# A change to a kernel

A Trainium2 kernel in raw Bass. Each change is traced through the code before it is run; then its result is given, and at the end why.

## The inputs

From the reference program:

~~~python
kernel_name = 'mk_gnn_ffn_d2_gnn_r32_6003b8'
~~~

The reference program's inputs, by name, type and shape:

~~~text
x: float32 [3125, 256]
src: int32 [53125]
dst: int32 [53125]
edge_type_8: int32 [53125]
edge_weight: float32 [53125]
node_type_4: int32 [3125]
L0_gnn_weight: float32 [5, 256, 256]
L0_gnn_w_ih: float32 [768, 256]
L0_gnn_w_hh: float32 [768, 256]
L0_gnn_b_ih: float32 [768]
L0_gnn_b_hh: float32 [768]
L0_ffn_router_w1: float32 [256, 128]
L0_ffn_router_b1: float32 [128]
L0_ffn_router_w2: float32 [128, 6]
L0_ffn_router_b2: float32 [6]
L0_ffn_expert_w1: float32 [6, 256, 256]
L0_ffn_expert_b1: float32 [6, 256]
L0_ffn_expert_w2: float32 [6, 256, 256]
L0_ffn_expert_b2: float32 [6, 256]
L0_ffn_expert_w3: float32 [6, 256, 256]
L0_ffn_expert_b3: float32 [6, 256]
L1_gnn_k_linears: float32 [4, 256, 256]
L1_gnn_q_linears: float32 [4, 256, 256]
L1_gnn_v_linears: float32 [4, 256, 256]
L1_gnn_a_linears: float32 [4, 256, 256]
L1_gnn_relation_att: float32 [8, 4, 64, 64]
L1_gnn_relation_msg: float32 [8, 4, 64, 64]
L1_gnn_relation_pri: float32 [8, 4]
L1_gnn_skip: float32 [4]
L1_ffn_gate_w: float32 [256, 8]
L1_ffn_gate_b: float32 [8]
L1_ffn_w1: float32 [8, 256, 1024]
L1_ffn_b1: float32 [8, 1024]
L1_ffn_w2: float32 [8, 1024, 256]
L1_ffn_b2: float32 [8, 256]
~~~

## The kernel

This version passes the check below. Parts that the changes do not touch are left out, as marked.

~~~python
from contextlib import ExitStack
import concourse.bass as bass
from concourse import mybir
ALU = mybir.AluOpType
ACT = mybir.ActivationFunctionType
AX = mybir.AxisListType
F32 = mybir.dt.float32
I32 = mybir.dt.int32
U32 = mybir.dt.uint32
N, D, E = 3125, 256, 53125
TP, NT, GT = 125, 25, 5
P = 128
FH = D // P
ET = -(-E // P)
EC = -(-ET // P)
NPAD = 3200
QUADS, BT, BEHIND = 8, 16, 6
# ... lines 18 to 27 stand in the diff
QROWS = N + 2 * TP
AGGC = 3264
DUMP = 3400
assert ET == ITERS * 4 * QUADS and ET == EB * BT and NT == NG * GT and AGGC >= N + P and QROWS > N + P and DUMP > PAD_DST
# ... lines 32 to 35 left out
ST, SG = 4, 8
SE = ST * P
VS = ET // ST
# ... lines 39 to 47 left out
ZERO_COLS = ((VB, COLS),) + tuple((c * CH, (c + 1) * CH) for c in range(NCH))
# ... lines 49 to 52 left out
def wait_own(eng, s, sem, value):
    eng.wait_ge(sem, value)
    eng.sem_inc(s.passed, 1)
def load_columns(nc, eng_type, row, at, count, top):
    _, values = nc.values_load_multi_w_load_instructions(row[0:1, bass.ds(at, count)], engines=(eng_type,), min_val=0, max_val=top,
                                                         skip_runtime_bounds_check_because="windows() takes them from sorted destinations below N and limits the last")
    return values
# ... lines 60 to 63 left out
    s.sb = lambda name, shape, dt=F32: ctx.enter_context(nc.sbuf_tensor(name, shape, dt))
    s.open_sems = []
    def sem(name):
        s.open_sems.append(nc.alloc_semaphore(name=name))
        return s.open_sems[-1]
    s.sem = sem
# ... lines 70 to 72 left out
    s.ident = s.sb("ident", [P, P])
# ... lines 74 to 78 left out
    s.base = s.sb("base", [1, EC * P], I32)
    s.last = s.sb("last", [1, EC * P], I32)
    s.stats_all = s.sb("stats", [P, NT, 6])
    s.stats = s.stats_all[0:TP]
    s.mv_all = s.sb("mv", [P, NT, 2])
    s.mv = s.mv_all[0:TP]
    s.rstd_all = s.sb("rstd", [P, NT])
    s.rstd = s.rstd_all[0:TP]
    s.is_type = s.sb("is_type", [TP, NT, TYPES])
    s.skip_type = s.sb("skip_type", [TP, NT, TYPES])
    s.eps = s.sb("eps", [P, 1])
    s.zero = s.sb("zero", [P, 1])
    s.bank = [ctx.enter_context(nc.psum_tensor(f"bank{i}", [P, 512], F32)) for i in range(8)]
# ... lines 92 to 97 left out
def phase_norm_to_T(nc, s, hT, tag, load=None, keep=None):
    with ExitStack() as ctx:
        slots = 2 * GT if keep else GT
        xn = ctx.enter_context(nc.sbuf_tensor(tag + "_xn", [TP, slots, D], F32))
        std = ctx.enter_context(nc.sbuf_tensor(tag + "_std", [TP, NT], F32))
        done, root, inverse = s.sem(tag + "_stats"), s.sem(tag + "_root"), s.sem(tag + "_inverse")
        clear, normed, turned, copied = s.sem(tag + "_clear"), s.sem(tag + "_normed"), s.sem(tag + "_turned"), s.sem(tag + "_copied")
        kept = [s.sem(f"{tag}_kept{n}") for n in range(2)] if keep else None
        block = ctx.enter_context(nc.Block())
# ... lines 107 to 123 left out
            def measure(c):
                for t in range(c * GT, (c + 1) * GT):
                    dve.bn_stats(s.stats[:, t, :], s.x[:, t, :]).then_inc(done, 1)
                for k, t in enumerate(range(c * GT, (c + 1) * GT)):
                    dve.wait_ge(done, c * 2 * GT + k + 1)
                    dve.bn_aggr(s.mv[:, t, :], s.stats[:, t, :]).then_inc(done, 1)
# ... lines 130 to 155 left out
            def deviation(c):
                group = slice(c * GT, (c + 1) * GT)
                act.wait_ge(done, (c + 1) * 2 * GT)
                act.activation(std[:, group], s.mv[:, group, 1], ACT.Sqrt, bias=s.eps[0:TP, :]).then_inc(root, 1)
# ... lines 160 to 169 left out
        def sb(name, shape, dt=F32):
            return ctx.enter_context(nc.sbuf_tensor(name, shape, dt))
# ... lines 172 to 175 left out
        w_in = sb("w_in", [P, LAYERS, FH, 3 * D])
# ... lines 177 to 183 left out
        junk = scratch[:, 0:2 * SE].rearrange("p (k n) -> p k n", k=2)
# ... lines 185 to 192 left out
        def take(n):
            room[0] += n
            return early[:, room[0] - n:room[0]]
# ... lines 196 to 202 left out
        lead, ones = take(P), take(P)
        corner, quarter, below = sb("corner", [P, EC + 1]), sb("quarter", [P, EC]), sb("below", [P, NCH])
        below_all, steps = sb("below_all", [1, NCH]), sb("steps", [1, 2, VS // SG + 1])
# ... lines 206 to 210 left out
        stats, mv, std, rstd = s.stats_all, s.mv_all, s.rstd_all, s.rstd_all
# ... lines 212 to 221 left out
        made, converted, led, keyed, key_t, addressed = (s.sem("e_" + n) for n in ("made", "converted", "led", "keyed", "key_t", "addressed"))
        keyed_at, ended = s.sem("e_keyed_at"), s.sem("e_ended")
        zero_need, counted, summed, needed, picked = (s.sem("e_" + n) for n in ("zero_need", "counted", "summed", "needed", "picked"))
# ... lines 225 to 229 left out
        x_in, w_loaded = s.sem("g_x_in"), s.sem("g_w_loaded")
# ... lines 231 to 233 left out
        done, root, inverse, normed = s.sem("g_stats"), s.sem("g_root"), s.sem("g_inverse"), s.sem("g_normed")
# ... lines 235 to 240 left out
        turned, turned_left = s.sem("g_turned"), s.sem("g_turned_left")
        norm_t, norm_left = s.sem("g_norm_t"), s.sem("g_norm_left")
        back_in = [s.sem(f"g_back_in{c}") for c in range(NCH)]
        block = ctx.enter_context(nc.Block())
# ... lines 245 to 841 left out
def phase_router(nc, s, xT, gate, weights):
    EX, EP = 6, 8
    with ExitStack() as ctx:
        def sb(name, shape, dt=F32):
            return ctx.enter_context(nc.sbuf_tensor(name, shape, dt))
        w1, b1, w2, b2, w_in = weights
        rh = sb("rh", [P, GT * TP])
        logits, probs, top, top_i, top_f = sb("logits", [TP, NT, EP]), sb("probs", [TP, NT, EP]), sb("top", [TP, NT, EP]), sb("top_i", [TP, NT, EP], U32), sb("top_f", [TP, NT, EP])
        one = [sb(f"r_one{n}", [TP, NT]) for n in range(4)]
        pick = sb("r_pick", [TP, NT, EP])
        hid, relu, lg, taken, v, e_done = (s.sem("r_" + n) for n in ("hid", "relu", "lg", "taken", "v", "exp"))
        block = ctx.enter_context(nc.Block())
# ... lines 854 to 883 left out
            def step(ins, alone=True):
                n[0] += 1
                ins.then_inc(v, 1)
                if alone:
                    dve.wait_ge(v, n[0])
            def side(ins):
                step(ins, alone=False)
# ... lines 891 to 930 left out
def phase_experts(nc, s, xT, gate, weights):
# ... lines 932 to 934 left out
    with ExitStack() as ctx:
        def sb(name, shape, dt=F32):
            return ctx.enter_context(nc.sbuf_tensor(name, shape, dt))
        w, b, b3, w_in = weights
        h1, h2 = sb("eh1", [P, 2, FH, CH]), sb("eh2", [P, 2, FH, CH])
        gate_now = sb("gate_now", [TP, GT, 8])
        mm, ev, om, oa, biased, gc = (s.sem("f_" + n) for n in ("mm", "ev", "om", "oa", "biased", "gc"))
        block = ctx.enter_context(nc.Block())
# ... lines 943 to 948 left out
            if e >= 2:
                order += [("o", e - 2, k) for k in range(GT)]
        hidden = [g for g in order if g[0] == "h"]
# ... lines 952 to 957 stand in the diff
            with pe.Fori(0, NT // GT) as c:
                nh = no = 0
                for g in order:
                    if g[0] == "h":
                        _, layer, e, m, q = g
                        at, n = cuts[q]
# ... lines 964 to 966 left out
                        for f in range(FH):
                            rhs = xT[:, f, bass.ds(c * CH + at, n)] if layer == 0 else h1[:, e % 2, f, at:at + n]
# ... lines 969 to 982 left out
        def _(act):
            act.wait_ge(w_in, 16 * (3 * EX + 3))
            act.sem_inc(ev, HB)
            with act.Fori(0, NT // GT) as c:
                for n, (_, layer, e, m, q) in enumerate(hidden):
                    at, size = cuts[q]
                    act.wait_ge(mm, c * NH + n + 1)
                    to = (h1 if layer == 0 else h2)[:, e % 2, m, at:at + size]
                    act.activation(to, s.bank[n % HB][:, 0:size], ACT.Relu, bias=b[layer][:, e * FH + m:e * FH + m + 1]).then_inc(ev, 1)
        @block.vector
        def _(dve):
            dve.sem_inc(oa, OB)
            dve.wait_ge(w_in, 16 * (3 * EX + 3))
            with dve.Fori(0, NT // GT) as c:
                wait_own(dve, s, oa, c * NO + OB)
                dve.tensor_copy(gate_now[:, :, :], gate[:, bass.ds(c * GT, GT), :]).then_inc(gc, 1)
                wait_own(dve, s, gc, c + 1)
                for no, (_, e, k) in enumerate(outs):
                    to = s.x[:, bass.ds(c * GT + k, 1), :].rearrange("p t n -> p (t n)")
                    if no >= GT:
                        dve.wait_ge(oa, c * NO + (no - GT + 1 + OB))
                    dve.scalar_tensor_tensor(out=to, in0=b3[:, e, :], scalar=gate_now[:, k, e:e + 1], in1=to, op0=ALU.mult, op1=ALU.add).then_inc(biased, 1)
                    dve.wait_ge(om, c * NO + no + 1)
# ... lines 1006 to 1011 stand in the diff
        gate = ctx.enter_context(nc.sbuf_tensor("gate", [TP, NT, 8], F32))
        def sb(name, shape):
            return ctx.enter_context(nc.sbuf_tensor(name, shape, F32))
# ... lines 1015 to 1019 left out
        r_in, w_in = s.sem("r_w_in"), s.sem("f_w_in")
        def load(sp):
# ... lines 1022 to 1024 left out
            sp.dma_start(rb2[:, :], a["L0_ffn_router_b2"].rearrange("(o e) -> o e", o=1).broadcast_to([TP, EX])).then_inc(r_in, 16)
            for n in (1, 2, 3):
                for e in range(EX):
                    sp.dma_start(w[n - 1][:, e], a[f"L0_ffn_expert_w{n}"][e].rearrange("(f p) n -> p f n", p=P)).then_inc(w_in, 16)
# ... lines 1029 to 1187 stand in the diff
            return ctx.enter_context(nc.sbuf_tensor("c_" + name, shape, dt))
        rows = sb("rows", [P, QUADS, 4, 2 * D])
        idx = sb("idx", [P, QUADS * 4], I32)
        q_win = sb("q_win", [P, 8, D])
        sel, selT = sb("sel", [P, QUADS, 4, P]), sb("selT", [P, 2, 4, P])
        prod, msg = sb("prod", [P, 2, 4, D]), sb("msg", [P, 2, 4, D])
        score, alpha = sb("score", [P, 2, BT * HEADS]), sb("alpha", [P, 2, BT * HEADS])
        key = sb("key", [BT * HEADS, 2, P])
        same, pen = sb("same", [BT * HEADS, P + 1]), sb("pen", [BT * HEADS, P + 1])
        fwd, seg, shifted, ex, total = (sb(n, [BT * HEADS, P]) for n in ("fwd", "seg", "shifted", "ex", "total"))
        share = sb("share", [P, BT * HEADS])
        names = ("up", "zeroed", "idx_ready", "sel_ready", "turned", "selT_ready", "q_done", "prod_done", "red_done", "score_t", "s_step",
                 "ex_done", "alpha_t", "alpha_ready", "msg_done", "agg_done", "win_done", "w_step", "stat_step", "share_done")
        (up, zeroed, idx_ready, sel_ready, turned, selT_ready, q_done, prod_done, red_done, score_t, s_step,
# ... lines 1202 to 1206 left out
        block = ctx.enter_context(nc.Block())
# ... lines 1208 to 1227 left out
        def _(pool):
            def gather(j, u, part):
# ... lines 1230 to 1233 left out
                for k in range(4):
                    pool.indirect_dma_start(out=rows[:, u, k, :], out_offset=None, in_=kv_dram,
                                            in_offset=bass.IndirectOffsetOnAxis(ap=idx[:, u * 4 + k:u * 4 + k + 1], axis=0)).then_inc(row_in[u], 16)
# ... lines 1237 to 1321 left out
        def _(dve):
# ... lines 1323 to 1326 left out
            def weigh(j, u):
                slot, k = (u - BEHIND) % QUADS, (u - BEHIND) // 4
# ... lines 1329 to 1335 left out
            def multiply(j, u):
# ... lines 1337 to 1348 left out
            def shift(j, u):
# ... lines 1350 to 1355 left out
                dve.tensor_scalar(pen[:, :], same[:, :], 1.0, BIG, ALU.subtract, ALU.mult).then_inc(s_step, 1)
# ... lines 1357 to 1363 left out
                dve.tensor_tensor(shifted[:, :], sc, seg[:, :], ALU.subtract).then_inc(s_step, 1)
# ... lines 1365 to 1372 left out
            def divide(j, u):
                k = u // 4 - 1
                n = BT * HEADS
                wait(dve, alpha_t, j * 2 + (k + 1))
                dve.reciprocal(share[:, :], s_bank[:, P + n:P + 2 * n]).then_inc(share_done, 1)
                wait(dve, share_done, j * 2 + (k + 1))
                dve.tensor_tensor(alpha[:, k % 2, :], s_bank[:, P:P + n], share[:, :], ALU.mult).then_inc(alpha_ready, 1)
            def step(j, u, part):
                if has_next(u, part):
                    if u == QUADS - 1:
                        select(j + 1, 0)
                    else:
# ... lines 1385 to 1392 stand in the diff
                    if u % 4 == 0:
# ... lines 1394 to 1399 stand in the diff
            dve.memset(aggT[:, :, :], 0.0).then_inc(up, 1)
            dve.wait_ge(up, 3)
            every_step(dve, step)
        @block.tensor
        def _(pe):
            def turn(j, u):
                wait(pe, sel_ready, j * QUADS + (u + 1))
                wait(pe, selT_ready, j * QUADS + u)
                for k in range(4):
                    i = pe.transpose(t_bank[:, k * P:(k + 1) * P], sel[:, u, k, :], s.ident[:, :])
                i.then_inc(turned, 1)
            def spread_queries(j, u):
                wait(pe, selT_ready, j * QUADS + (u + 1))
                for h in range(2):
                    wait(pe, prod_done, j * (QUADS * 2) + (2 * u + h - 3))
                    for k in range(2 * h, 2 * h + 2):
                        slot = (u * 4 + k) % 8
                        wait(pe, q_in[slot], j * (4 * 16) + (u // 2 + 1) * 16)
                        i = pe.matmul(q_bank[(2 * u + h) % 4][:, k % 2 * D:(k % 2 + 1) * D], selT[:, u % 2, k, :], q_win[:, slot, :], start=True, stop=True)
                    i.then_inc(q_done, 1)
            def gather_messages(j, u):
                slot = (u - BEHIND) % QUADS
                wait(pe, msg_done, j * QUADS + (u - BEHIND + 1))
                for h in range(2):
                    wait(pe, win_done, j * (QUADS * 2) + (2 * (u - BEHIND) + h - 1))
                    for k in range(2):
                        for f in range(FH):
                            at = (2 * k + f) * P
# ... lines 1428 to 1454 left out
def phase_borders(nc, s, a, edge_cols, stat, stat_dram, agg_dram, wa, wa_in):
    ENTS = 2 * ET
    FULL_C, REST = ENTS // P, ENTS % P
    with ExitStack() as ctx:
        def sb(name, shape, dt=F32):
            return ctx.enter_context(nc.sbuf_tensor("b_" + name, shape, dt))
# ... lines 1461 to 1465 left out
        summed = sb("summed", [P, FH, ENTS])
        rows = sb("rows", [P, FULL_C + 1, D])
        here, after, dump = (sb(n, [P, FULL_C + 1]) for n in ("here", "after", "dump"))
        to = sb("to", [P, FULL_C + 1], I32)
        stat_out, st_in, keys_in, here_in, made, v, e_done, spread, turned, left, placed = (
            s.sem("b_" + n) for n in ("stat_out", "st_in", "keys_in", "here_in", "made", "v", "e_done", "spread", "turned", "left", "placed"))
        marks = {}
        block = ctx.enter_context(nc.Block())
        @block.sync
        def _(sp):
            sp.dma_start(stat_dram.rearrange("h (t z) -> (h t) z", t=BT), stat[:, :, :].rearrange("p b z -> p (b z)")).then_inc(stat_out, 16)
            sp.dma_start(keys[:, :], s.ends_dram[0:ENTS].rearrange("(o e) -> o e", o=1).broadcast_to([P, ENTS])).then_inc(keys_in, 16)
            sp.wait_ge(stat_out, 16)
            sp.dma_start(st[:, :, :, :].rearrange("h t b z -> h (t b z)"), stat_dram).then_inc(st_in, 16)
            for t in range(TYPES):
                sp.dma_start(wa[:, :, t, :], a["L1_gnn_a_linears"][t].rearrange("(f p) n -> p f n", p=P)).then_inc(wa_in, 16)
# ... lines 1482 to 1484 left out
            def step(ins):
                n[0] += 1
                ins.then_inc(v, 1)
                dve.wait_ge(v, n[0])
            def side(ins):
                n[0] += 1
                ins.then_inc(v, 1)
# ... lines 1492 to 1589 left out
        rows = ctx.enter_context(nc.sbuf_tensor("a_rows", [TP, NT, D], F32))
        staged, mm, added, turned = (s.sem("a_" + n) for n in ("staged", "mm", "added", "turned"))
        rows_in = s.sem("a_rows_in")
        block = ctx.enter_context(nc.Block())
        @block.sync
        def _(sp):
            by_tile = agg_dram[0:N].rearrange("(t p) n -> p t n", p=TP)
            sp.dma_start(rows[0:SPRAY], by_tile[0:SPRAY]).then_inc(rows_in, 16)
            sp.dma_start(rows[SPRAY:TP], by_tile[SPRAY:TP]).then_inc(rows_in, 16)
# ... lines 1599 to 1620 left out
            def turn(i):
                if i >= 3:
                    pe.wait_ge(staged, i - 2)
                for f in range(FH):
                    mm_ = pe.transpose(s.bank[5 + i % 3][:, f * TP:(f + 1) * TP], rows[:, i, f * P:(f + 1) * P], s.ident[0:TP, 0:TP])
                mm_.then_inc(turned, 1)
# ... lines 1627 to 1643 left out
    q_dram = nc.dram_tensor("q_dram", [QROWS, D], F32, kind="Internal").ap()
# ... lines 1645 to 1649 left out
        def sb(name, shape):
            return ctx.enter_context(nc.sbuf_tensor(name, shape, F32))
# ... lines 1652 to 1664 left out
        def sb(name, shape, dt=F32):
            return ctx.enter_context(nc.sbuf_tensor("z_" + name, shape, dt))
        xT = sb("xT", [P, FH, NPAD])
        wg, bg = sb("wg", [P, FH, MX]), sb("bg", [TP, MX])
        x_tile = sb("x_tile", [P, GT, FH, TP])
        probs, spread, hot, count, before = (sb(n, [TP, NT, MX]) for n in ("probs", "spread", "hot", "count", "before"))
        top, top_i = sb("top", [TP, NT, 8]), sb("top_i", [TP, NT, 8], U32)
        best, pos, kept, far, red = (sb(n, [TP, NT]) for n in ("best", "pos", "kept", "far", "red"))
        upto, ones = sb("upto", [TP, TP]), sb("ones", [TP, TP])
        zero_row, zero_seq = sb("zero_row", [P, D]), sb("zero_seq", [TP, NT])
        w_in = s.sem("z_w_in")
# ... lines 1676 to 1680 left out
        staged, lg, taken, v, e_done, made, p, zeroed, z_up = (s.sem("z_" + n) for n in ("staged", "lg", "taken", "v", "e_done", "made", "p", "zeroed", "z_up"))
        marks = {}
        block = ctx.enter_context(nc.Block())
        @block.gpsimd
        def _(pool):
            pool.memset(ones[:, :], 1.0).then_inc(made, 1)
            pool.memset(upto[:, :], 1.0).then_inc(made, 1)
            pool.wait_ge(made, 2)
            pool.affine_select(out=upto[:, :], in_=upto[:, :], compare_op=ALU.is_ge, fill=0.0, base=0, pattern=[[1, TP]], channel_multiplier=-1).then_inc(made, 1)
            pool.memset(zero_row[:, :], 0.0).then_inc(z_up, 1)
        @block.sync
        def _(sp):
            sp.wait_ge(z_up, 1)
            sp.dma_start(buf_dram.rearrange("(p r) f -> p r f", p=P), zero_row[:, :].rearrange("p (o f) -> p o f", o=1).broadcast_to([P, BUF // P, D])).then_inc(zeroed, 16)
            sp.wait_ge(zeroed, 16)
# ... lines 1696 to 1698 left out
            def step(ins, alone=True):
                n[0] += 1
                ins.then_inc(v, 1)
                if alone:
                    dve.wait_ge(v, n[0])
            def side(ins):
                step(ins, alone=False)
# ... lines 1706 to 1780 left out
        xn = ctx.enter_context(nc.sbuf_tensor("xn", [TP, NT, D], F32))
        normed, sent = s.sem("i_normed"), s.sem("i_sent")
        block = ctx.enter_context(nc.Block())
        @block.vector
        def _(dve):
            for t in range(NT):
                dve.tensor_scalar(xn[:, t, :], s.x[:, t, :], s.mv[:, t, 0:1], s.rstd[:, t:t + 1], ALU.subtract, ALU.mult).then_inc(normed, 1)
        @block.gpsimd
        def _(pool):
            for t in range(NT):
                pool.wait_ge(normed, t + 1)
                pool.indirect_dma_start(out=buf_dram, out_offset=bass.IndirectOffsetOnAxis(ap=slot_in[:, t:t + 1], axis=0), in_=xn[:, t, :],
                                        in_offset=None, bounds_check=MX * CAP - 1, oob_is_err=False).then_inc(sent, 16)
            pool.wait_ge(sent, 16 * NT)
# ... lines 1795 to 1805 left out
        def sb(name, shape, dt=F32):
            return ctx.enter_context(nc.sbuf_tensor("x_" + name, shape, dt))
        w1, w2, b1, b2, in1, in2, b_in = weights
        rows, rowsT = sb("rows", [P, 2, RT, D]), sb("rowsT", [P, 2, FH, CAP])
        hid, y = sb("hid", [P, 2, HM, CAP]), sb("y", [P, 2, RT, D])
        turned, te, hm, he, ym, ye = (s.sem("x_" + n) for n in ("turned", "te", "hm", "he", "ym", "ye"))
        stored = [s.sem(f"x_stored{k}") for k in range(2)]
        block = ctx.enter_context(nc.Block())
        PAIRS = MX // 2
# ... lines 1815 to 1821 left out
            def store(e, k):
                sp.wait_ge(ye, e * RT + (RT + 2))
                sp.dma_start(y_dram[bass.ds(e * CAP, WHOLE * P), :].rearrange("(r p) f -> p r f", p=P), y[:, k, 0:WHOLE, :]).then_inc(stored[k], 16)
                sp.dma_start(y_dram[bass.ds(e * CAP + WHOLE * P, REST), :], y[0:REST, k, WHOLE, :]).then_inc(stored[k], 16)
# ... lines 1826 to 1900 left out
def phase_combine(nc, s, y_dram, slot_out, keep, out):
    with ExitStack() as ctx:
        def sb(name, shape):
            return ctx.enter_context(nc.sbuf_tensor("o_" + name, shape, F32))
        rows = sb("rows", [TP, NT, D])
# ... lines 1906 to 1908 left out
        block = ctx.enter_context(nc.Block())
# ... lines 1910 to 1912 left out
        def _(pool):
            for t in range(NT):
                pool.indirect_dma_start(out=rows[:, t, :], out_offset=None, in_=y_dram,
                                        in_offset=bass.IndirectOffsetOnAxis(ap=slot_out[:, t:t + 1], axis=0)).then_inc(row_in[t // GT], 16)
        @block.vector
        def _(dve):
            n = [0]
            def step(ins, alone=True):
                n[0] += 1
                ins.then_inc(v, 1)
                if alone:
                    dve.wait_ge(v, n[0])
            def side(ins):
                step(ins, alone=False)
            def joined():
                dve.wait_ge(v, n[0])
            for c in range(NT // GT):
                group = slice(c * GT, (c + 1) * GT)
# ... lines 1931 to 1943 left out
        def _(act):
            for t in range(NT):
                act.wait_ge(row_in[t // GT], 16 * GT)
                act.activation(rows[:, t, :], rows[:, t, :], ACT.Copy, scale=keep[:, t:t + 1]).then_inc(kept, 1)
        @block.sync
        def _(sp):
            for c in range(NT // GT):
                sp.wait_ge(added, c + 1)
                sp.dma_start(out_rows[:, c * GT:(c + 1) * GT, :], s.x[:, c * GT:(c + 1) * GT, :]).then_inc(stored, 16)
            sp.wait_ge(stored, 16 * (NT // GT))
def phase_switch(nc, s, a, out):
    buf_dram = nc.dram_tensor("buf_dram", [BUF, D], F32, kind="Internal").ap()
    y_dram = nc.dram_tensor("y_dram", [MX * CAP, D], F32, kind="Internal").ap()
    with ExitStack() as ctx:
        slot_in = ctx.enter_context(nc.sbuf_tensor("slot_in", [TP, NT], I32))
        slot_out = ctx.enter_context(nc.sbuf_tensor("slot_out", [TP, NT], I32))
        keep = ctx.enter_context(nc.sbuf_tensor("keep", [TP, NT], F32))
        with ExitStack() as w_ctx:
            def sb(name, shape):
                return w_ctx.enter_context(nc.sbuf_tensor("x_" + name, shape, F32))
            w1, w2 = sb("w1", [P, 2, FH, MF]), sb("w2", [P, 2, MF // P, D])
            b1, b2 = sb("b1", [P, MX * (MF // P)]), sb("b2", [P, MX, D])
            in1, in2 = ([s.sem(f"x_in{n}_{k}") for k in range(2)] for n in (1, 2))
            b_in = s.sem("x_b_in")
            weights = w1, w2, b1, b2, in1, in2, b_in
            def load(sp):
# ... lines 1970 to 1973 left out
                sp.dma_start(b2[:, :, :], a["L1_ffn_b2"].rearrange("(o e) n -> o e n", o=1).broadcast_to([P, MX, D])).then_inc(b_in, 16)
# ... lines 1975 to 1978 left out
def build(nc, a, out, stop="0123"):
    with ExitStack() as ctx:
        s = open_shared(nc, ctx, a)
# ... lines 1982 to 1992 stand in the diff
        if "2" in stop:
            phase_attention(nc, s, a)
            end_stage(nc, s)
# ... lines 1996 to 1999 left out
        with nc.Block() as block:
            @block.sync
            def _(sp):
                sp.dma_start(out.rearrange("(t p) f -> p t f", p=TP), s.x[:, :, :]).then_inc(stored, 16)
                sp.wait_ge(stored, 16)
_INS = ["x", "src", "dst", "edge_type_8", "edge_weight", "node_type_4", "w_msgT", "w_ihT", "w_hhT", "b_ih_cols", "b_hh_cols",
        "L0_ffn_router_w1", "router_b1_cols", "L0_ffn_router_w2", "L0_ffn_router_b2", "L0_ffn_expert_w1", "expert_b1_cols", "L0_ffn_expert_w2",
        "expert_b2_cols", "L0_ffn_expert_w3", "L0_ffn_expert_b3",
        "L1_gnn_k_linears", "L1_gnn_q_linears", "L1_gnn_v_linears", "L1_gnn_a_linears", "rel_attT", "L1_gnn_relation_msg", "priT", "L1_gnn_skip",
# ... lines 2009 to 2023 left out
    for side in ("ih", "hh"):
# ... lines 2025 to 2035 left out
~~~

## The check

Each version is built for the chip and then run in the instruction-level simulator with its race detector on. The run must end, and the outputs must be finite and agree with the reference within bounds. A version can fail by a data race, a semaphore race, a deadlock, NaN or inf, wrong values, a read of memory that it has not written, or a refusal by the build. The simulator fills memory that was never written with NaN and refuses most reads of bytes that still belong to an earlier tile.

## Change 1, to the kernel above

~~~diff
--- before.py
+++ after.py
@@ -18,10 +18,12 @@
 EB, ITERS = ET // BT, ET // (4 * QUADS)
 S_STEPS = 7
 SPRAY = 112
-ACTIVATION, SP = mybir.EngineType.Activation, mybir.EngineType.SP
+ACTIVATION, SP, TENSOR = mybir.EngineType.Activation, mybir.EngineType.SP, mybir.EngineType.PE
 PAD_DST = 3348
 LAYERS = 5
 RELS, TYPES, HEADS, DK = 8, 4, 4, 64
+SORTED = (N + TYPES * (P - 1)) // P
+NOWHERE = 65536
 NG, GN = NT // GT, GT * TP
 CUTS = (-(-GN // 2), GN // 2)
 GATES = 6
@@ -952,6 +954,24 @@
         outs = [g for g in order if g[0] == "o"]
         NH, NO = len(hidden), len(outs)
         HB, OB = 4, 4
+        ids, away, nothing = sb("ids", [TP, NT], I32), sb("away", [P, SORTED], I32), sb("nothing", [P, D])
+        filled, drawn, named = (s.sem("f_" + n) for n in ("filled", "drawn", "named"))
+        @block.gpsimd
+        def _(pool):
+            pool.iota(ids[:, :], pattern=[[TP, NT]], base=0, channel_multiplier=1).then_inc(drawn, 1)
+            pool.memset(away[:, :], NOWHERE).then_inc(drawn, 1)
+            pool.memset(nothing[:, :], 0.0).then_inc(drawn, 1)
+            pool.wait_ge(drawn, 3)
+            pool.wait_ge(filled, 16 * 2)
+            for n in range(NT):
+                pool.indirect_dma_start(out=s.node_dram, out_offset=bass.IndirectOffsetOnAxis(ap=s.slot[:, n:n + 1], axis=0), in_=ids[:, n:n + 1],
+                                        in_offset=None).then_inc(named, 16)
+            pool.wait_ge(named, 16 * NT)
+        @block.sync
+        def _(sp):
+            sp.wait_ge(drawn, 3)
+            sp.dma_start(s.node_dram.rearrange("(p k) o -> p (k o)", p=P), away[:, :]).then_inc(filled, 16)
+            sp.dma_start(s.xs_dram.rearrange("(p k) n -> p k n", p=P), nothing[:, :].unsqueeze(1).to_broadcast([P, SORTED, D])).then_inc(filled, 16)
         @block.tensor
         def _(pe):
             pe.wait_ge(w_in, 16 * (3 * EX + 3))
@@ -1006,6 +1026,65 @@
                     dve.wait_ge(biased, c * NO + no + 1)
                     dve.scalar_tensor_tensor(out=to, in0=s.bank[HB + no % OB][0:TP, 0:D], scalar=gate_now[:, k, e:e + 1], in1=to,
                                              op0=ALU.mult, op1=ALU.add).then_inc(oa, 1)
+def phase_sort(nc, s):
+    with ExitStack() as ctx:
+        def sb(name, shape, dt=F32):
+            return ctx.enter_context(nc.sbuf_tensor("k_" + name, shape, dt))
+        upto, ones = sb("upto", [TP, TP]), sb("ones", [TP, TP])
+        count, before = sb("count", [TP, NT, TYPES]), sb("before", [TP, NT, TYPES])
+        zero_seq, steps, junk = sb("zero_seq", [TP, NT]), sb("steps", [TP, NT + 3]), sb("junk", [TP, NT + 3])
+        tiles, ends, shift = sb("tiles", [TP, TYPES]), sb("ends", [TP, TYPES]), sb("shift", [TP, TYPES])
+        place, kind = sb("place", [TP, NT]), sb("kind", [1, SORTED])
+        made, v, p = s.sem("k_made"), s.sem("k_v"), s.sem("k_p")
+        everyone = s.is_type[:, :, :].rearrange("p t y -> p (t y)")
+        block = ctx.enter_context(nc.Block())
+        @block.gpsimd
+        def _(pool):
+            pool.memset(ones[:, :], 1.0).then_inc(made, 1)
+            pool.memset(upto[:, :], 1.0).then_inc(made, 1)
+            pool.wait_ge(made, 2)
+            pool.affine_select(out=upto[:, :], in_=upto[:, :], compare_op=ALU.is_ge, fill=0.0, base=0, pattern=[[1, TP]], channel_multiplier=-1).then_inc(made, 1)
+            pool.iota(steps[:, :], pattern=[[1, NT + 3]], base=0, channel_multiplier=0, allow_small_or_imprecise_dtypes=True).then_inc(made, 1)
+        @block.tensor
+        def _(pe):
+            pe.wait_ge(made, 3)
+            pe.matmul(s.bank[5][0:TP, 0:NT * TYPES], upto[:, :], everyone, start=True, stop=True)
+            pe.matmul(s.bank[6][0:TP, 0:NT * TYPES], ones[:, :], everyone, start=True, stop=True).then_inc(p, 1)
+        @block.vector
+        def _(dve):
+            n = [0]
+            def side(ins):
+                n[0] += 1
+                ins.then_inc(v, 1)
+            def step(ins):
+                side(ins)
+                dve.wait_ge(v, n[0])
+            step(dve.memset(zero_seq[:, :], 0.0))
+            dve.wait_ge(p, 1)
+            step(dve.tensor_copy(count[:, :, :], s.bank[6][0:TP, 0:NT * TYPES].rearrange("p (t y) -> p t y", y=TYPES)))
+            for y in range(TYPES):
+                side(dve.tensor_tensor_scan(before[:, :, y], zero_seq[:, :], count[:, :, y], 0.0, ALU.add, ALU.add))
+            dve.wait_ge(v, n[0])
+            dve.wait_ge(made, 4)
+            step(dve.tensor_scalar(steps[:, :], steps[:, :], float(P), None, ALU.mult))
+            for y in range(TYPES):
+                step(dve.tensor_scalar(junk[:, :], steps[:, :], before[:, NT - 1, y:y + 1], 0.0, ALU.is_lt, ALU.add, accum_out=tiles[:, y:y + 1]))
+            step(dve.tensor_tensor_scan(ends[:, :], zero_seq[:, 0:TYPES], tiles[:, :], 0.0, ALU.add, ALU.add))
+            step(dve.tensor_tensor(shift[:, :], ends[:, :], tiles[:, :], ALU.subtract))
+            step(dve.tensor_scalar(shift[:, :], shift[:, :], float(P), 1.0, ALU.mult, ALU.subtract))
+            step(dve.tensor_tensor(before[:, :, :], before[:, :, :], count[:, :, :], ALU.subtract))
+            step(dve.tensor_tensor(before[:, :, :], before[:, :, :], s.bank[5][0:TP, 0:NT * TYPES].rearrange("p (t y) -> p t y", y=TYPES), ALU.add))
+            for y in range(TYPES):
+                side(dve.tensor_scalar(count[:, :, y], before[:, :, y], shift[:, y:y + 1], None, ALU.add))
+            dve.wait_ge(v, n[0])
+            step(dve.tensor_tensor(count[:, :, :], count[:, :, :], s.is_type[:, :, :], ALU.mult))
+            step(dve.tensor_reduce(place[:, :], count[:, :, :], AX.X, ALU.add))
+            step(dve.tensor_copy(s.slot[:, :], place[:, :]))
+            step(dve.tensor_scalar(steps[:, :], steps[:, :], 1.0 / P, None, ALU.mult))
+            step(dve.tensor_scalar(kind[:, :], steps[0:1, 0:SORTED], ends[0:1, 0:1], None, ALU.is_ge))
+            for y in range(1, TYPES - 1):
+                step(dve.scalar_tensor_tensor(out=kind[:, :], in0=steps[0:1, 0:SORTED], scalar=ends[0:1, y:y + 1], in1=kind[:, :], op0=ALU.is_ge, op1=ALU.add))
+            step(dve.tensor_copy(s.kind_of[:, :], kind[:, :]))
 def phase_ffn0(nc, s, a):
     with ExitStack() as ctx:
         xT = ctx.enter_context(nc.sbuf_tensor("xT0", [P, FH, NPAD], F32))
@@ -1029,159 +1108,204 @@
             for n in (1, 2):
                 sp.dma_start(b[n - 1][:, :], a[f"expert_b{n}_cols"]).then_inc(w_in, 16)
             sp.dma_start(b3[:, :, :], a["L0_ffn_expert_b3"].rearrange("(o e) n -> o e n", o=1).broadcast_to([TP, EX, D])).then_inc(w_in, 16)
+        phase_sort(nc, s)
         phase_norm_to_T(nc, s, xT, "n1", load)
         phase_router(nc, s, xT, gate, (rw1, rb1, rw2, rb2, r_in))
         phase_experts(nc, s, xT, gate, (w, b, b3, w_in))
 def phase_tables(nc, s, a, q_dram, kv_dram):
     W3 = 3 * D
+    MAPS = 2 * HEADS
+    PARTS = ((0, 512), (512, W3))
     with ExitStack() as ctx:
         def sb(name, shape, dt=F32):
-            return ctx.enter_context(nc.sbuf_tensor(name, shape, dt))
-        xT = sb("xT1", [P, FH, N + TP])
-        w = sb("wqkv", [P, FH, TYPES, W3])
-        rel = sb("rel", [P, 2, FH, RELS, DK])
-        pri = sb("pri", [P, FH * RELS])
-        x_tile = sb("x_tile", [P, 2, FH, TP])
-        qkv = sb("qkv", [TP, 2, W3])
-        kvT = sb("kvT", [P, 2, 2, FH, TP])
-        tab = sb("tab", [TP, 2, RELS, 2, D])
-        names = ("w_in", "z", "scaled", "staged", "mm", "summed", "turned", "kv", "tm", "te")
-        w_in, z, scaled, staged, mm, summed, turned, kv, tm, te = (s.sem("t_" + n) for n in names)
-        q_stored = [s.sem(f"t_q_stored{n}") for n in range(2)]
-        t_stored = [s.sem(f"t_t_stored{n}") for n in range(2)]
-        NW = 3 * TYPES + 3 * HEADS + 2
-        MAPS = 2 * HEADS
-        PAIRS = NT // 2
+            return ctx.enter_context(nc.sbuf_tensor("t_" + name, shape, dt))
+        xn, std = sb("xn", [TP, NT, D]), sb("std", [TP, NT])
+        w, rel, pri = sb("wqkv", [P, FH, TYPES, W3]), sb("rel", [P, 2, FH, RELS, DK]), sb("pri", [P, FH * RELS])
+        node = sb("node", [P, SORTED], I32)
+        x_rows, xT = sb("x_rows", [P, 3, D]), sb("xT", [P, 2, FH, P])
+        qkv, kvT = sb("qkv", [P, 2, W3]), sb("kvT", [P, 2, 2, FH, P])
+        tab = sb("tab", [P, 2, RELS, 2, D])
+        names = ("w_in", "z", "scaled", "done", "root", "inverse", "normed", "sorted", "x_turned", "x_left", "mm", "out", "turned", "kv_left", "tab_mm", "tab_act", "tab_dve")
+        (w_in, z, scaled, done, root, inverse, normed, sorted_in, x_turned, x_left, mm, out, turned, kv_left, tab_mm, tab_act, tab_dve) = (s.sem("t_" + n) for n in names)
+        x_in = [s.sem(f"t_x_in{k}") for k in range(3)]
+        q_sent, t_sent = ([s.sem(f"t_{n}{k}") for k in range(2)] for n in ("q_sent", "t_sent"))
+        NW = 3 * TYPES + 3 * HEADS + 3
         kv_rows = kv_dram.rearrange("(n r) f -> n (r f)", r=RELS)
-        with nc.Block() as block:
-            @block.vector
-            def _(dve):
-                dve.memset(tab[:, 0, 0, 0, :], 0.0).then_inc(z, 1)
-            @block.sync
-            def _(sp):
-                for n, name in enumerate(("q", "k", "v")):
-                    for t in range(TYPES):
-                        sp.dma_start(w[:, :, t, n * D:(n + 1) * D], a[f"L1_gnn_{name}_linears"][t].rearrange("(f p) n -> p f n", p=P)).then_inc(w_in, 16)
-                sp.wait_ge(z, 1)
-                for n in range(2):
-                    sp.dma_start(q_dram[N + n * TP:N + (n + 1) * TP, :], tab[:, 0, 0, 0, :]).then_inc(w_in, 16)
-                for h in range(HEADS):
-                    at = DK * (h % 2)
-                    sp.dma_start(rel[at:at + DK, 0, h // 2, :, :], a["rel_attT"][:, h].rearrange("r e d -> e r d")).then_inc(w_in, 16)
-                    sp.dma_start(rel[at:at + DK, 1, h // 2, :, :], a["L1_gnn_relation_msg"][:, h].rearrange("r d e -> d r e")).then_inc(w_in, 16)
-                    sp.dma_start(pri[at:at + DK, (h // 2) * RELS:(h // 2 + 1) * RELS], a["priT"][h:h + 1, :].broadcast_to([DK, RELS])).then_inc(w_in, 16)
-        phase_norm_to_T(nc, s, xT, "n2")
+        x_bank, kv_bank = s.bank[3], s.bank[4]
         block = ctx.enter_context(nc.Block())
+        def qkv_bank(t, part):
+            return s.bank[t % 2 * 2][:, :] if part == 0 else s.bank[1][:, t % 2 * D:(t % 2 + 1) * D]
+        def tab_bank(t, m):
+            return s.bank[5 + (t * MAPS + m) % 3]
         @block.sync
         def _(sp):
-            def store(t, k):
-                rows = bass.ds(t * TP, TP)
-                sp.wait_ge(summed, t * 8 + 12)
-                sp.dma_start(q_dram[rows, :], qkv[:, k, 0:D]).then_inc(q_stored[k], 16)
-                sp.wait_ge(te, t * MAPS + (MAPS + 2))
-                flat = tab[:, k].rearrange("p r w d -> p (r w d)")
-                sp.dma_start(kv_rows[bass.ds(t * TP, SPRAY)], flat[0:SPRAY]).then_inc(t_stored[k], 16)
-                sp.dma_start(kv_rows[bass.ds(t * TP + SPRAY, TP - SPRAY)], flat[SPRAY:TP]).then_inc(t_stored[k], 16)
-            with sp.Fori(0, PAIRS) as j:
-                store(j * 2, 0)
-                store(j * 2 + 1, 1)
-            store(NT - 1, 0)
-            sp.wait_ge(q_stored[0], 16 * (PAIRS + 1))
-            sp.wait_ge(q_stored[1], 16 * PAIRS)
-            sp.wait_ge(t_stored[0], 32 * (PAIRS + 1))
-            sp.wait_ge(t_stored[1], 32 * PAIRS)
+            for n, name in enumerate(("q", "k", "v")):
+                for y in range(TYPES):
+                    sp.dma_start(w[:, :, y, n * D:(n + 1) * D], a[f"L1_gnn_{name}_linears"][y].rearrange("(f p) n -> p f n", p=P)).then_inc(w_in, 16)
+            sp.dma_start(node[:, :], s.node_dram.rearrange("(k p) o -> p (k o)", p=P), allow_slow_non_contiguous=True).then_inc(w_in, 16)
+            for h in range(HEADS):
+                at = DK * (h % 2)
+                sp.dma_start(rel[at:at + DK, 0, h // 2, :, :], a["rel_attT"][:, h].rearrange("r e d -> e r d")).then_inc(w_in, 16)
+                sp.dma_start(rel[at:at + DK, 1, h // 2, :, :], a["L1_gnn_relation_msg"][:, h].rearrange("r d e -> d r e")).then_inc(w_in, 16)
+                sp.dma_start(pri[at:at + DK, (h // 2) * RELS:(h // 2 + 1) * RELS], a["priT"][h:h + 1, :].broadcast_to([DK, RELS])).then_inc(w_in, 16)
+            sp.wait_ge(z, 1)
+            for n in range(2):
+                sp.dma_start(q_dram[N + n * TP:N + (n + 1) * TP, :], tab[0:TP, 0, 0, 0, :]).then_inc(w_in, 16)
+            sp.wait_ge(sorted_in, 16 * NT)
+            for t in range(SORTED):
+                if t >= 3:
+                    sp.wait_ge(x_turned, t - 2)
+                sp.dma_start(x_rows[:, t % 3, :], s.xs_dram[t * P:(t + 1) * P, :]).then_inc(x_in[t % 3], 16)
+        @block.gpsimd
+        def _(pool):
+            for t in range(NT):
+                pool.wait_ge(normed, t + 1)
+                pool.indirect_dma_start(out=s.xs_dram, out_offset=bass.IndirectOffsetOnAxis(ap=s.slot[:, t:t + 1], axis=0), in_=xn[:, t, :],
+                                        in_offset=None).then_inc(sorted_in, 16)
+            pool.wait_ge(w_in, 16 * NW)
+            for t in range(SORTED):
+                pool.wait_ge(out, 2 * t + 1)
+                pool.indirect_dma_start(out=q_dram, out_offset=bass.IndirectOffsetOnAxis(ap=node[:, t:t + 1], axis=0), in_=qkv[:, t % 2, 0:D],
+                                        in_offset=None, bounds_check=N - 1, oob_is_err=False).then_inc(q_sent[t % 2], 16)
+                pool.wait_ge(tab_act, MAPS // 2 * (t + 1))
+                pool.wait_ge(tab_dve, MAPS // 2 * (t + 1))
+                pool.indirect_dma_start(out=kv_rows, out_offset=bass.IndirectOffsetOnAxis(ap=node[:, t:t + 1], axis=0), in_=tab[:, t % 2].rearrange("p r w d -> p (r w d)"),
+                                        in_offset=None, bounds_check=N - 1, oob_is_err=False).then_inc(t_sent[t % 2], 16)
+            for k in range(2):
+                pool.wait_ge(q_sent[k], 16 * len(range(k, SORTED, 2)))
+                pool.wait_ge(t_sent[k], 16 * len(range(k, SORTED, 2)))
         @block.scalar
         def _(act):
-            def evacuate(t, k, j):
+            def deviation(c):
+                group = slice(c * GT, (c + 1) * GT)
+                act.wait_ge(done, (c + 1) * 2 * GT)
+                act.activation(std[:, group], s.mv[:, group, 1], ACT.Sqrt, bias=s.eps[0:TP, :]).then_inc(root, 1)
+            def place_x(t):
+                act.wait_ge(x_turned, t + 1)
+                if t >= 2:
+                    act.wait_ge(mm, 2 * t - 2)
+                act.copy(xT[:, t % 2], x_bank[:, t % 2 * D:(t % 2 + 1) * D].rearrange("p (f n) -> p f n", f=FH)).then_inc(x_left, 1)
+            def place_kv(t):
                 act.wait_ge(turned, t + 1)
+                if t >= 2:
+                    act.wait_ge(tab_mm, MAPS * (t - 1))
                 for n in range(2):
-                    act.copy(kvT[:, k, n], s.bank[4][:, n * FH * TP:(n + 1) * FH * TP].rearrange("p (f n) -> p f n", f=FH)).then_inc(kv, 1)
-                if j is not None:
-                    wait_own(act, s, t_stored[k], j * 32)
-                for m in range(MAPS):
-                    h = m % HEADS
-                    act.wait_ge(tm, t * MAPS + (m + 1))
-                    act.copy(tab[:, k, :, m // HEADS, h * DK:(h + 1) * DK],
-                             s.bank[5 + m % 3][0:TP, :].rearrange("p (r d) -> p r d", r=RELS)).then_inc(te, 1)
-            act.wait_ge(scaled, 2)
-            act.sem_inc(te, 2)
-            for k in range(2):
-                act.copy(x_tile[:, k], xT[:, :, k * TP:(k + 1) * TP]).then_inc(staged, 1)
-            def round_of(j, first):
-                for k in range(2):
-                    evacuate(j * 2 + k, k, None if first else j)
-                    act.wait_ge(mm, j * 8 + (4 * k + 4))
-                    act.copy(x_tile[:, k], xT[:, :, bass.ds(j * (2 * TP) + (2 + k) * TP, TP)]).then_inc(staged, 1)
-            round_of(0, True)
-            with act.Fori(1, PAIRS) as j:
-                round_of(j, False)
-            evacuate(NT - 1, 0, PAIRS)
+                    act.copy(kvT[:, t % 2, n], kv_bank[:, n * D:(n + 1) * D].rearrange("p (f n) -> p f n", f=FH)).then_inc(kv_left, 1)
+            def place_maps(t):
+                if t >= 2:
+                    act.wait_ge(t_sent[t % 2], 16 * (t // 2))
+                for m in range(0, MAPS, 2):
+                    act.wait_ge(tab_mm, t * MAPS + m + 1)
+                    act.copy(tab[:, t % 2, :, m // HEADS, m % HEADS * DK:(m % HEADS + 1) * DK], tab_bank(t, m)[:, :].rearrange("p (r d) -> p r d", r=RELS)).then_inc(tab_act, 1)
+            for c in range(NG):
+                deviation(c)
+            act.wait_ge(scaled, 1)
+            place_x(0)
+            place_x(1)
+            place_kv(0)
+            for t in range(SORTED):
+                if t + 2 < SORTED:
+                    place_x(t + 2)
+                place_maps(t)
+                if t + 1 < SORTED:
+                    place_kv(t + 1)
         @block.vector
         def _(dve):
-            dve.sem_inc(summed, 4)
+            def measure(c):
+                for t in range(c * GT, (c + 1) * GT):
+                    dve.bn_stats(s.stats[:, t, :], s.x[:, t, :]).then_inc(done, 1)
+                for k, t in enumerate(range(c * GT, (c + 1) * GT)):
+                    dve.wait_ge(done, c * 2 * GT + k + 1)
+                    dve.bn_aggr(s.mv[:, t, :], s.stats[:, t, :]).then_inc(done, 1)
+            def scale(c):
+                group = slice(c * GT, (c + 1) * GT)
+                dve.wait_ge(root, c + 1)
+                dve.reciprocal(s.rstd[:, group], std[:, group]).then_inc(inverse, 1)
+                dve.wait_ge(inverse, c + 1)
+                for t in range(c * GT, (c + 1) * GT):
+                    dve.tensor_scalar(xn[:, t, :], s.x[:, t, :], s.mv[:, t, 0:1], s.rstd[:, t:t + 1], ALU.subtract, ALU.mult).then_inc(normed, 1)
+            def take(t):
+                if t >= 2:
+                    dve.wait_ge(q_sent[t % 2], 16 * (t // 2))
+                    dve.wait_ge(turned, t - 1)
+                for part, (lo, hi) in enumerate(PARTS):
+                    dve.wait_ge(mm, 2 * t + part + 1)
+                    dve.tensor_copy(qkv[:, t % 2, lo:hi], qkv_bank(t, part)).then_inc(out, 1)
+            def place_maps(t):
+                if t >= 2:
+                    dve.wait_ge(t_sent[t % 2], 16 * (t // 2))
+                for m in range(1, MAPS, 2):
+                    dve.wait_ge(tab_mm, t * MAPS + m + 1)
+                    dve.tensor_copy(tab[:, t % 2, :, m // HEADS, m % HEADS * DK:(m % HEADS + 1) * DK], tab_bank(t, m)[:, :].rearrange("p (r d) -> p r d", r=RELS)).then_inc(tab_dve, 1)
+            dve.memset(tab[:, 0, 0, 0, :], 0.0).then_inc(z, 1)
+            measure(0)
+            for c in range(NG):
+                if c + 1 < NG:
+                    measure(c + 1)
+                scale(c)
             dve.wait_ge(w_in, 16 * NW)
             att = rel[:, 0].rearrange("p f r d -> p (f r) d")
             dve.scalar_tensor_tensor(out=att, in0=att, scalar=1.0 / DK ** 0.5,
                                      in1=pri[:, :].rearrange("p (r o) -> p r o", o=1).broadcast_to([P, FH * RELS, DK]),
-                                     op0=ALU.mult, op1=ALU.mult).then_inc(scaled, 2)
-            def accumulate(t, k, j):
-                if j is not None:
-                    wait_own(dve, s, q_stored[k], j * 16)
-                for y in range(TYPES):
-                    dve.wait_ge(mm, t * 4 + y + 1)
-                    one = s.is_type[:, bass.ds(t, 1), y]
-                    for part, (lo, hi) in enumerate(((0, 512), (512, W3))):
-                        bank, to = s.bank[2 * (y % 2) + part][0:TP, 0:hi - lo], qkv[:, k, lo:hi]
-                        if y == 0:
-                            dve.tensor_scalar(to, bank, one, None, ALU.mult).then_inc(summed, 1)
-                        else:
-                            dve.wait_ge(summed, t * 8 + 2 * y + part - 1 + 4)
-                            dve.scalar_tensor_tensor(out=to, in0=bank, scalar=one, in1=to, op0=ALU.mult, op1=ALU.add).then_inc(summed, 1)
-            accumulate(0, 0, None)
-            accumulate(1, 1, None)
-            with dve.Fori(1, PAIRS) as j:
-                accumulate(j * 2, 0, j)
-                accumulate(j * 2 + 1, 1, j)
-            accumulate(NT - 1, 0, PAIRS)
+                                     op0=ALU.mult, op1=ALU.mult).then_inc(scaled, 1)
+            take(0)
+            for t in range(SORTED):
+                if t + 1 < SORTED:
+                    take(t + 1)
+                place_maps(t)
         @block.tensor
         def _(pe):
-            def typed(t, k):
-                pe.wait_ge(staged, t + 1)
-                for y in range(TYPES):
-                    pe.wait_ge(summed, t * 8 + 2 * y + 2)
-                    for part, (lo, hi) in enumerate(((0, 512), (512, W3))):
-                        for f in range(FH):
-                            i = pe.matmul(s.bank[2 * (y % 2) + part][0:TP, 0:hi - lo], x_tile[:, k, f, :], w[:, f, y, lo:hi], start=(f == 0), stop=(f == FH - 1))
+            def turn_x(t):
+                pe.wait_ge(x_in[t % 3], 16 * (t // 3 + 1))
+                if t:
+                    pe.wait_ge(x_left, t)
+                for f in range(FH):
+                    i = pe.transpose(x_bank[:, t % 2 * D + f * P:t % 2 * D + (f + 1) * P], x_rows[:, t % 3, f * P:(f + 1) * P], s.ident[:, :])
+                i.then_inc(x_turned, 1)
+            def typed(t):
+                pe.wait_ge(x_left, t + 1)
+                if t:
+                    pe.wait_ge(out, 2 * t)
+                for part, (lo, hi) in enumerate(PARTS):
+                    for f in range(FH):
+                        i = pe.matmul(qkv_bank(t, part), xT[:, t % 2, f, :], w[:, f, bass.ds(kinds[t % BATCH], 1), lo:hi].rearrange("p o n -> p (o n)"), start=(f == 0), stop=(f == FH - 1))
                     i.then_inc(mm, 1)
-            def turn(t, k):
-                pe.wait_ge(summed, t * 8 + 12)
-                pe.wait_ge(kv, t * 2 + 2)
+            def turn(t):
+                pe.wait_ge(out, 2 * t + 2)
+                if t:
+                    pe.wait_ge(kv_left, 2 * t)
                 for n in range(4):
-                    i = pe.transpose(s.bank[4][:, n * TP:(n + 1) * TP], qkv[:, k, D + n * P:D + (n + 1) * P], s.ident[0:TP, 0:TP])
+                    i = pe.transpose(kv_bank[:, n * P:(n + 1) * P], qkv[:, t % 2, D + n * P:D + (n + 1) * P], s.ident[:, :])
                 i.then_inc(turned, 1)
-            def tables(t, k):
-                pe.wait_ge(kv, t * 2 + 4)
+            def tables(t):
+                pe.wait_ge(kv_left, 2 * t + 2)
                 for m in range(MAPS):
                     h = m % HEADS
                     at = DK * (h % 2)
-                    pe.wait_ge(te, t * MAPS + max(m, 2 if m else 1))
-                    pe.matmul(s.bank[5 + m % 3][0:TP, :], kvT[at:at + DK, k, m // HEADS, h // 2, :], rel[at:at + DK, m // HEADS, h // 2, :, :].rearrange("p r d -> p (r d)"),
-                              start=True, stop=True, tile_position=(at, 0)).then_inc(tm, 1)
+                    g = t * MAPS + m - 3
+                    if g >= 0:
+                        pe.wait_ge(tab_dve if g % 2 else tab_act, g // 2 + 1)
+                    pe.matmul(tab_bank(t, m)[:, :], kvT[at:at + DK, t % 2, m // HEADS, h // 2, :], rel[at:at + DK, m // HEADS, h // 2, :, :].rearrange("p r d -> p (r d)"),
+                              start=True, stop=True, tile_position=(at, 0)).then_inc(tab_mm, 1)
+            BATCH = 7
+            kinds = []
             pe.wait_ge(w_in, 16 * NW)
-            pe.wait_ge(scaled, 2)
-            typed(0, 0)
-            turn(0, 0)
-            with pe.Fori(0, PAIRS) as j:
-                typed(j * 2 + 1, 1)
-                tables(j * 2, 0)
-                turn(j * 2 + 1, 1)
-                typed(j * 2 + 2, 0)
-                tables(j * 2 + 1, 1)
-                turn(j * 2 + 2, 0)
-            tables(NT - 1, 0)
-        @block.gpsimd
-        def _(pool):
-            pool.sem_inc(kv, 2)
+            pe.wait_ge(scaled, 1)
+            turn_x(0)
+            turn_x(1)
+            kinds[:] = load_columns(nc, TENSOR, s.kind_of, 0, BATCH, TYPES - 1)
+            typed(0)
+            turn(0)
+            for t in range(SORTED):
+                if t + 2 < SORTED:
+                    turn_x(t + 2)
+                if t + 1 < SORTED:
+                    if (t + 1) % BATCH == 0:
+                        kinds[:] = load_columns(nc, TENSOR, s.kind_of, t + 1, BATCH, TYPES - 1)
+                    typed(t + 1)
+                tables(t)
+                if t + 1 < SORTED:
+                    turn(t + 1)
 def phase_attend(nc, s, q_dram, kv_dram, agg_dram, aggT, edge_cols, stat):
     with ExitStack() as ctx:
         def sb(name, shape, dt=F32):
@@ -1385,8 +1509,6 @@
                         select(j, u + 1)
                 if has_batch(u, part) and u % 4 == 2:
                     divide(j, u)
-                if part != "tail":
-                    multiply(j, u)
                 if has_messages(u, part):
                     weigh(j, u)
                 if has_batch(u, part):
@@ -1394,6 +1516,8 @@
                         shift(j, u)
                     if u % 4 == 1:
                         normalise(j, u)
+                if part != "tail":
+                    multiply(j, u)
             dve.memset(same[:, 0:1], 0.0).then_inc(up, 1)
             dve.memset(same[:, P:P + 1], 0.0).then_inc(up, 1)
             select(0, 0)
@@ -1982,11 +2106,15 @@
         s.a_dram = nc.dram_tensor("a_dram", [AR, COLS], F32, kind="Internal").ap()
         s.a_flat = s.a_dram.rearrange("r (c o) -> (r c) o", o=1)
         s.a_zero = s.a_dram.rearrange("(p r) n -> p r n", p=P)
+        s.node_dram = nc.dram_tensor("node_dram", [SORTED * P, 1], I32, kind="Internal").ap()
+        s.xs_dram = nc.dram_tensor("xs_dram", [SORTED * P, D], F32, kind="Internal").ap()
         s.dst_dram = nc.dram_tensor("dst_dram", [ET, P], F32, kind="Internal").ap()
         s.ends_dram = nc.dram_tensor("ends_dram", [2 * (ET + 1)], F32, kind="Internal").ap()
         s.kw_dram = nc.dram_tensor("kw_dram", [2, ET * P], F32, kind="Internal").ap()
         phase_gated_gnn(nc, s, a)
         end_stage(nc, s)
+        s.slot = s.sb("slot", [TP, NT], I32)
+        s.kind_of = s.sb("kind_of", [1, SORTED], I32)
         if "1" in stop:
             phase_ffn0(nc, s, a)
             end_stage(nc, s)
~~~

### Trace

1. The diff, hunk by hunk.
 - Constants: `TENSOR`, `SORTED = (3125 + 4*127)//128 = 28`, `NOWHERE = 65536`.
 - `phase_experts`: Pool and SP fill `node_dram` and `xs_dram`, then scatter `ids` by `s.slot`; sems `drawn`, `filled`, `named`.
 - `phase_sort` (new): banks 5 and 6, sems `made`, `p`, `v`; writes `s.slot` and `s.kind_of`. `phase_ffn0` calls it first.
 - `phase_tables`: rewritten over 28 sorted tiles of 128 rows; banks 0 to 7.
 - Attend `step`: `multiply` moves to the end.
 - `build`: two DRAM tensors and two SBUF tensors.

2. Sort arithmetic. `upto` keeps 1 where column >= partition, so bank 5 is an inclusive count inside each tile. Bank 6 is the tile's total on every partition. The scan makes `before` inclusive over tiles, and `before - count + bank5` is the inclusive rank. `shift = (ends - tiles)*128 - 1`, so the slot is zero-based inside its type's region. `tiles` counts steps 0, 128, .., 3456 below the total, which is the ceiling. The four ceilings sum to at most 28, so slots stay below 3584, and `steps` has NT + 3 = 28 columns. Multiplying by `is_type` and reducing keeps one type. `kind` adds three comparisons and ends in 0..3, within `top = TYPES - 1`. All values are small integers, exact in fp32.

3. Sort ordering. Do the four scans marked `side` finish before use? `dve.wait_ge(v, n[0])` follows them, and again after the four writes of `count[:, :, y]`. `p` sits on the second matmul; the Trainium skill's TensorE page states that matmuls complete in program order, so both banks are ready. Each VectorE operation has at most one PSUM tensor input, and SBUF inputs all start at partition 0.

4. Can `made >= 3` on TensorE be met by the `iota` rather than `affine_select`? Both are Pool instructions. The GPSIMD page has each instruction complete only after all eight cores, and each core takes instructions in order, so `iota` cannot finish before `affine_select`. `pool.wait_ge(made, 2)` orders the fill before the select, and VectorE waits for 4.

5. Experts. `ids` is `p + 125*n`, the node number of `s.x[p, n]`. SP waits `drawn` 3, so all three sources exist. Pool waits `filled` 32, the full count of two DMAs, before its 25 scatters, whose rows are distinct. `named` 400 closes them. Every row of `xs_dram` becomes zero or a normalised row, so padding rows are not NaN. Whether left-out lines give Pool or SP other work in this block is not visible.

6. `w_in` count. 12 linears + 1 `node` + 12 relation loads + 2 zero rows = 27, and `NW = 12 + 12 + 3 = 27`. VectorE increments `z` before anything that waits on `w_in`, so SP can issue the last two. Their read of `tab` precedes ScalarE's overwrite, since TensorE waits for all of `w_in`. The strided `node` load makes 3584 element descriptors, 224 per engine over 16, far below the limit.

7. Normalising. `measure(c+1)` precedes `scale(c)`; ScalarE's `deviation(c)` waits 10(c+1) and VectorE's `scale` waits `root` c+1. Pool scatters after `normed` t+1; SP waits `sorted_in` 400 before reading `xs_dram`. Pool does not wait for `w_in` until those scatters are issued, so no cycle forms here.

8. Input rotation. At t = 3 SP waits `x_turned` 1, which frees `x_rows` slot 0; at t = 27 it waits 25, tile 24, the same slot. `x_in[k]` has one DMA in flight. `turn_x(t)` waits `x_left` t before writing the other half of bank 3, so ScalarE is not reading that bank. `place_x(t)` waits `mm` 2t-2, which ends `typed(t-2)` on the same `xT` slot.

9. Output banks. `typed(1)` uses bank 2 and the upper half of bank 1; does it collide with VectorE reading bank 1's lower half for tile 0? It waits `out` 2, after both copies. Bank 4: `turn(t)` waits `kv_left` 2t. Banks 5..7 rotate on g = 8t + m - 3; for t = 1, m = 0, g = 5 waits `tab_dve` 3, the third odd map, the previous user of that bank. Even g likewise names ScalarE's count. Row tiles alternate at 0 and 64, but neighbouring maps use different banks and a reused bank has been drained.

10. First trips for a cycle. TensorE: turn_x 0, 1, typed 0, turn 0, then turn_x 2, typed 1, tables 0, turn 1. ScalarE: x 0, x 1, kv 0, x 2, maps 0, kv 1. VectorE: take 0, take 1, maps 0. tables 0 needs kv 0, already earlier on ScalarE; turn 1 needs take 1, already before maps 0. At t = 14, VectorE's take 15 needs the query scatter of tile 13; Pool reaches it after map scatter 12, whose maps are done. Maps 14 need map scatter 12 complete. At t = 27 the guards drop turn_x, typed and turn 28. No circular wait appears.

11. Reuse of `qkv` and `tab`. `take(t)` waits both the query scatter of t-2 and `turned` t-1, so neither reader survives. Pool's `out >= 2t+1` covers columns 0..511, which include q. Its map scatter waits both counts at 4(t+1). Final Pool waits are 16*14 per slot. `kvT` reuse waits `tab_mm` 8(t-1).

12. Scatter bounds. A pad index 65536 exceeds N-1 and is dropped with `oob_is_err=False`. In `kv_rows` the row is 4096 floats; 65536 times 16 KiB is 2^30 bytes, inside a signed 32-bit value. All 3125 real rows of both tables are written, and q's extra 250 rows are zeroed.

13. Dynamic weights. `kinds` is loaded at 0, 7, 14, 21 before the matching `typed`; 28 is a whole number of batches. `w[:, f, ds(k,1), lo:hi]` is a free-axis selection giving 512 or 256 moving columns, one bank each. The register capacity of TensorE is not stated. `unsqueeze`, `to_broadcast` and `allow_slow_non_contiguous` are builder names this excerpt does not show elsewhere, a small build risk.

14. Space. `phase_tables` holds roughly 25.6K for `xn`, 24K for `w`, 32K for `tab` and 24K for the rest, close to the removed `xT1`-based layout. Growth is small.

15. The attend move. Does anything before `multiply(u)` now need it? At u = 4, `shift` handles the batch of u = 0..3, completed in step 3. `weigh` handles u - 6, and at u = 6 `divide` has produced batch 0. PE's `spread_queries(u)` asks `prod_done` at most 2u - 2, below the 2u that `multiply(u-1)` supplies; even u + 1 asks only 2u. The waits inside `weigh`, `multiply` and most of the ScalarE order are left out, so a cycle through them cannot be excluded, though no printed line shows one.

16. Weighing. No fault found follows from the printed lines. The riskiest new access is the rotating `tab` and `tab_bank` use, closed by `pe.wait_ge(tab_dve if g % 2 else tab_act, g // 2 + 1)` and the `t_sent` waits. Residual risks are a build refusal over a builder call and the unseen attend waits. The forecast is a pass.

Verdict before the run: it passes the check (chance of passing: 75 in 100).

### Result

The version passed the check. It also gave the right result on a Trainium2 chip.

## Why change 1 passed

A near version failed with a data race:

~~~text
PsumBankConflict: PSUM bank conflict (core 0): Activation READ(bank3) and the earlier PE WRITE(bank3) both use PSUM bank 3, partitions 0-31, and nothing orders them: the earlier instruction is PE instruction #4561 and engine Activation is only synchronized with PE instructions through #4559.
Prior Instruction I-13668 :  PE Matmult out=[dt.float32@bank3_set+384:[[512, 128], [1, 128]]] in=[dt.float32@ident_set:[[128, 128], [1, 128]], dt.float32@t_x_rows_set+384:[[768, 128], [1, 128]]] start_tensor_calc=True stop_tensor_calc=True is_transpose=True tile_size=(128, 128) tile_position=(0, 0)  update:S[t_x_turned]++1
[cut]
~~~

From that version to this one:

~~~diff
--- before.py
+++ after.py
@@ -1258,6 +1258,6 @@
             def turn_x(t):
                 pe.wait_ge(x_in[t % 3], 16 * (t // 3 + 1))
-                if t >= 2:
-                    pe.wait_ge(x_left, t - 1)
+                if t:
+                    pe.wait_ge(x_left, t)
                 for f in range(FH):
                     i = pe.transpose(x_bank[:, t % 2 * D + f * P:t % 2 * D + (f + 1) * P], x_rows[:, t % 3, f * P:(f + 1) * P], s.ident[:, :])
@@ -1265,6 +1265,6 @@
             def typed(t):
                 pe.wait_ge(x_left, t + 1)
-                if t >= 2:
-                    pe.wait_ge(out, 2 * t - 2)
+                if t:
+                    pe.wait_ge(out, 2 * t)
                 for part, (lo, hi) in enumerate(PARTS):
                     for f in range(FH):
~~~

The easiest place to break was PSUM bank 3, `x_bank`, where even and odd tiles take halves of one bank. Disjoint halves do not help: the Trainium skill's PSUM page forbids TensorE to write a bank and quadrant while ScalarE reads it, and the message applies that to bank 3, partitions 0-31.

In the near version `turn_x` waited only `if t >= 2:` for `x_left` t - 1, so `turn_x(1)` had no such wait. The message's write is at `bank3_set+384` from `t_x_rows_set+384`: odd half, row slot 1, f = 1. That fits tile 1, likely against `place_x(0)`, whose `act.wait_ge(x_turned, t + 1)` covers only tile 0: synchronised through #4559, the write is #4561.

The passing version has `pe.wait_ge(x_left, t)` under `if t:`, so `place_x(t - 1)` has read the bank before tile t writes it, and `x_turned` covers the other direction.

Bank 1 has the same layout in `qkv_bank`. There the order held in both versions: TensorE issues `turn(0)` before `typed(1)`, and `turn(0)` waits for `out` 2, so VectorE has read tile 0's banks; `turn(t - 1)` covers `typed(t)` in the same way. The new `pe.wait_ge(out, 2 * t)` states that order again and removes no fault of its own (not run alone).

The trace in hindsight. The forecast was right. Step 8 decided it: bank 3 closed by `x_left` t. Step 9's wait of `out` 2 for tile 1 is there too, though `turn(0)` has already waited for that count. One slip: step 10 says "At t = 27 the guards drop turn_x, typed and turn 28"; the `turn_x` dropped at t = 27 is tile 29, tile 28's being dropped at t = 26. The no-cycle finding stands. Step 16 named `tab_bank` as the riskiest access; the near run failed at bank 3, which step 8 had closed. The pass settles the doubts about the builder calls and TensorE's registers in step 13, the space in step 14 and the attend order in step 15, which rested partly on left-out lines.

To carry over. When a pipeline puts two tiles in halves of one PSUM bank and the reader of a tile waits only for that tile's write, check that the write of tile t waits for the read of tile t - 1, from t = 1 on, and not merely for the last reader of its own half.
